# A change to a kernel

A Trainium2 kernel in raw Bass. Each change is traced through the code before it is run; then its result is given, and at the end why.

## The inputs

From the reference program:

~~~python
kernel_name = 'mk_seq_postln_d2_jaxref_r8_7d7fcf'
~~~

The reference program's inputs, by name, type and shape:

~~~text
L0_attn_x: float32 [8, 256, 128]
L0_attn_Wq: float32 [128, 128]
L0_attn_bq: float32 [128]
L0_attn_Wk: float32 [128, 128]
L0_attn_bk: float32 [128]
L0_attn_Wv: float32 [128, 128]
L0_attn_bv: float32 [128]
L0_attn_Wo: float32 [128, 128]
L0_attn_bo: float32 [128]
L0_ffn_Ws: float32 [128, 8]
L0_ffn_bs: float32 [8]
L0_ffn_W1: float32 [8, 128, 512]
L0_ffn_b1: float32 [8, 512]
L0_ffn_W2: float32 [8, 512, 128]
L0_ffn_b2: float32 [8, 128]
L1_attn_Wq: float32 [128, 128]
L1_attn_bq: float32 [128]
L1_attn_Wl: float32 [128, 32]
L1_attn_bl: float32 [32]
L1_attn_Wk: float32 [32, 128]
L1_attn_bk: float32 [128]
L1_attn_Wv: float32 [32, 128]
L1_attn_bv: float32 [128]
L1_attn_Wo: float32 [128, 128]
L1_attn_bo: float32 [128]
L1_ffn_keys: float32 [16, 128]
L1_ffn_w1: float32 [16, 512, 128]
L1_ffn_b1: float32 [16, 512]
L1_ffn_w2: float32 [16, 128, 512]
L1_ffn_b2: float32 [16, 128]
L1_ffn_rw: float32 [16, 128]
L1_ffn_rb: float32 [16]
~~~

## The kernel

This version passes the check below. Parts that the changes do not touch are left out, as marked.

~~~python
from contextlib import ExitStack
import numpy as np
import concourse.bass as bass
from concourse import mybir
F32 = mybir.dt.float32
F16 = mybir.dt.float16
BF16 = mybir.dt.bfloat16
I32 = mybir.dt.int32
ALU = mybir.AluOpType
ACT = mybir.ActivationFunctionType
AX = mybir.AxisListType
P = 128
TOK = 2048
NT = TOK // P
L = 256
NB = TOK // L
# ... lines 17 to 22 left out
SCALE = float(np.float32(1.0) / np.sqrt(np.float32(HD)))
EPS = 1e-5
E0, E1 = 8, 16
F = 512
NF = F // P
CAP = TOK // E0
TOPK = 4
LAT = 32
CH = 512
NROWS = [E0 * NT, E1 * NT]
KT = [n // P for n in NROWS]
NJT = [E0 * CAP // P, TOK * TOPK // P + E1]
DUMMY = TOK
ROWS = TOK
XW = [P + E0 + 1, P + 2 * E1]
EARLY = 12
TURN = [(0, 4), (4, 8), (8, 12), (12, 14), (14, 16)]
WB, W2AT = F, F + NF
WROW = W2AT + F
FIRST, LAST = -6, 4
PADT = 4
NBITS = 30
def soft_units(u):
    return {2: [0], 3: [1], 4: [2], 5: [3], 6: [4], 7: [5, 6], 8: [7], 9: [8], 10: [9], 11: [10, 11],
            12: [12], 13: [13], 14: [14], 15: [15]}.get(u, [])
def soft_units_alone(u):
    return soft_units(2) + soft_units(3) if u == 1 else soft_units(u + 2) if u > 1 else []
def program(nc, d):
    ctx = ExitStack()
    with ctx:
        def sb(name, shape, dt=F32):
            return ctx.enter_context(nc.sbuf_tensor(name, shape, dt))
        def sem(name):
            return ctx.enter_context(nc.semaphore(name))
        ident = sb("ident", [P, P])
        ident_h = sb("ident_h", [P, P], F16)
        tri = sb("tri", [P, P], BF16)
        ones_b = sb("ones_b", [P, P], BF16)
        ones = sb("ones", [P, P])
        bits = sb("bits", [P, NBITS // 2 * 4], I32)
        ropec = sb("ropec", [P, 2, HD])
# ... lines 64 to 79 stand in the diff
        rwT = sb("rwT", [P, E1])
        rb = sb("rb", [P, E1])
# ... lines 82 to 88 stand in the diff
        stats = sb("stats", [P, NT, 6])
        mv = sb("mv", [P, NT, 2])
        rstd = sb("rstd", [P, NT])
# ... lines 92 to 98 stand in the diff
        rt2 = sb("rt2", [P, 2, 2 * P])
        aug = [sb(f"aug{i}", [P, 2, 2 * H, HP], F16) for i in range(2)]
        vaug = [sb(f"vaug{i}", [P, 2, H, HP]) for i in range(2)]
        QT = [sb(f"QT{i}", [P, NJ, L], F16) for i in range(2)]
        KB = [sb(f"KB{i}", [P, NJ, 4, L], F16) for i in range(2)]
        QT2 = sb("QT2", [P, NJ, L], F16)
        mx = sb("mx", [P, 2, H])
        mneg = sb("mneg", [P, 2, H])
        prob = sb("prob", [P, 8, 2, L])
        OT = sb("OT", [P, 2, 2, L])
        rden = sb("rden", [P, 2, 16])
        on = sb("on", [P, 2, H, HD])
        oxT = sb("oxT", [P, L])
        lg = sb("lg", [P, NT, E1])
        pr = sb("pr", [P, NT, E1])
        pr0 = pr[:, :, :].rearrange("p t e -> p (t e)")[:, 0:P]
        prob_of = [pr0.rearrange("p (t e) -> p t e", e=E0), pr[:, :, :]]
        gate = sb("gate", [P, NT, 2 * E1])
        dest = gate[:, :, E1:2 * E1]
        row_base = sb("row_base", [P, NT])
        gtm = sb("gtm", [P, NT, E1])
        eqm = sb("eqm", [P, NT, E1])
        eqb = sb("eqb", [P, NT, E0], BF16)
        cum = [sb(f"cum{i}", [P, NT, E1 // 2 + E1]) for i in range(2)]
        cmp_ = sb("cmp", [P, NT, E1])
        score = cmp_[:, :, 0:E1]
        cnt = sb("cnt", [P, E0], BF16)
        prT = sb("prT", [P, P])
        passed = [sb(f"passed{c}", [P, P], BF16) for c in range(3)]
        same_col = sb("same_col", [P, P], BF16)
        col = sb("col", [P, NT])
        col2 = sb("col2", [P, NT])
        xsq = XB[:, :, :]
        xn2 = sb("xn2", [P, NT])
        top8 = sb("top8", [P, NT, 8])
        thr = sb("thr", [P, 1])
        warm = sb("warm", [P, 1])
        eps = sb("eps", [P, 1])
        thr_wide = sb("thr_wide", [P, P])
        cand = sb("cand", [P, 4])
        need = sb("need", [P, E0])
# ... lines 140 to 142 left out
        cuts = np.cumsum([0, 4 * W2AT, 4 * (P + 2 * E1)])
# ... lines 144 to 151 left out
        own_sum = Wflat[:, E0 * WROW:E0 * WROW + TOK].rearrange("p (t c) -> p t c", c=P)
# ... lines 153 to 162 left out
        before = sb("before", [P, P], BF16)
# ... lines 164 to 173 left out
        selz = sb("selz", [P, 1 + E1 * NT], BF16)
        nrow = sb("nrow", [P, 2], BF16)
        padi = sb("padi", [P, 2], I32)
        padb = sb("padb", [P, 2], BF16)
        lo = sb("lo", [P, 2])
        padp = sb("padp", [P, 2])
        lom = sb("lom", [P, 2, NJT[1]])
        RH = sb("RH", [P, 2, P + 1], F16)
        indj = sb("indj", [P, 2, NJT[1]], F16)
        ej_tab = sb("ej_tab", [P, NJT[1] + 2 * PADT], I32)
        gcol = sb("gcol", [P, 8])
        ind = sb("ind", [P, 2, 2, P], F16)
        hit = sb("hit", [P, 2, P])
        tok = sb("tok", [P, 2, 1])
        tpad = sb("tpad", [P, 2, 1])
        idx_g = sb("idx_g", [P, 4], I32)
        idx_s = sb("idx_s", [P, 8], I32)
        bank = [ctx.enter_context(nc.psum_tensor(f"bank{i}", [P, 512], F32)) for i in range(8)]
        half = [b[:, :].bitcast(F16) for b in bank]
        S1B, STB, OTB, M5, M6, M7 = (0, 1), (2, 3), 4, 5, 6, 7
        consts_in = sem("consts_in")
        weights_in = sem("weights_in")
        stream_in = sem("stream_in")
        bias_in = sem("bias_in")
        first_in = sem("first_in")
        x_in = sem("x_in")
        zeroed = sem("zeroed")
        xr_ready = [sem("xr_ready0"), sem("xr_ready1")]
        lat_done = sem("lat_done")
        lat_ready = sem("lat_ready")
        proj_done = sem("proj_done")
        qkv_ready = sem("qkv_ready")
        rope_step = sem("rope_step")
        split_step = sem("split_step")
        aug_ready = sem("aug_ready")
        vaug_ready = sem("vaug_ready")
        tq_done = sem("tq_done")
        tq_ready = sem("tq_ready")
        tk_done = sem("tk_done")
        kb_act = sem("kb_act")
        kb_dve = sem("kb_dve")
        bias_step = sem("bias_step")
        xb_ready = sem("xb_ready")
        s1_done = sem("s1_done")
        s1_used = sem("s1_used")
        m_step = sem("m_step")
        m_ready = sem("m_ready")
        tq2_done = sem("tq2_done")
        tq2_ready = sem("tq2_ready")
        st_done = sem("st_done")
        exp_done = sem("exp_done")
        av_done = sem("av_done")
        ot_ready = sem("ot_ready")
        bt_done = sem("bt_done")
        rden_ready = sem("rden_ready")
        on_ready = sem("on_ready")
        ox_done = sem("ox_done")
        ox_ready = sem("ox_ready")
        pj_done = sem("pj_done")
        y_ready = sem("y_ready")
        batch_stats = sem("batch_stats")
        var_ready = sem("var_ready")
        rstd_ready = sem("rstd_ready")
        scale_ready = sem("scale_ready")
        neg_ready = sem("neg_ready")
        tail_dve = sem("tail_dve")
        tail_pool = sem("tail_pool")
        turned = sem("turned")
        xt_ready = sem("xt_ready")
        br_ready = sem("br_ready")
        root_ready = sem("root_ready")
        shift_ready = sem("shift_ready")
        join_dve = sem("join_dve")
        join_act = sem("join_act")
        join_turned = sem("join_turned")
        join_xt = sem("join_xt")
        count_ready = sem("count_ready")
        wr_ready = sem("wr_ready")
        ksq_done = sem("ksq_done")
        lg_done = sem("lg_done")
        rstep = sem("rstep")
        lsh_ready = sem("lsh_ready")
        lexp_ready = sem("lexp_ready")
        xsq_ready = sem("xsq_ready")
# ... lines 258 to 311 left out
        def proj_bank(b, t):
            return bank[2 * b + t if isinstance(b, int) and b < 2 else M5]
        def latent_bank(b):
            return bank[OTB if isinstance(b, int) and b == 1 else M5]
# ... lines 316 to 354 left out
        def sum_buffer(j):
            e = j // (CAP // P)
            return 2 if e == E0 - 1 else e % 2
# ... lines 358 to 361 left out
        def rope(engine, lay, b, par):
# ... lines 363 to 367 left out
            cos = ropec[:, :, :].unsqueeze(2).to_broadcast([P, 2, n, HD])
            sin = ropes[:, :, :].unsqueeze(2).to_broadcast([P, 2, n, HD])
# ... lines 370 to 382 left out
        def build_aug(engine, lay, b, par):
# ... lines 384 to 392 left out
            one = ones[:, 0:HD].unsqueeze(1).unsqueeze(1).to_broadcast([P, H, 2, HD])
            for t in range(2):
# ... lines 395 to 398 left out
                qin = s4[:, t, 0:H, :].unsqueeze(2).to_broadcast([P, H, 2, HD])
                kin = s4[:, t, H:2 * H, :].unsqueeze(2).to_broadcast([P, H, 2, HD])
# ... lines 401 to 416 left out
        def _(sp):
            sp.dma_start(XT[:, 0:2 * L], d["xT"][:, 0:2 * L]).then_inc(stream_in, 16)
            sp.dma_start(wqkv0[:, :], d["wqkv0"]).then_inc(stream_in, 16)
            sp.dma_start(braw[:, :], d["braw"]).then_inc(bias_in, 16)
            sp.dma_start(ident[:, :], d["c_ident"]).then_inc(bias_in, 16)
# ... lines 422 to 424 left out
            sp.dma_start(XT[:, 2 * L:TOK], d["xT"][:, 2 * L:TOK]).then_inc(x_in, 16)
            for lay in range(2):
                sp.dma_start(bo[lay][:, :], d[f"bo{lay}"].to_broadcast([P, P])).then_inc(weights_in, 16)
                sp.dma_start(wo[lay][:, :], d[f"wo{lay}"]).then_inc(weights_in, 16)
            for dst, src in ((wq1, "wq1"), (wl1, "wl1"), (bl1, "bl1"), (wkv1, "wkv1"), (ws0, "ws0"),
                             (keysT, "keysT"), (rwT, "rwT"), (b2[0], "b2_0"), (b2[1], "b2_1")):
                sp.dma_start(dst[:], d[src]).then_inc(weights_in, 16)
            sp.dma_start(bs0[:, :], d["bs0"].to_broadcast([P, E0])).then_inc(weights_in, 16)
            sp.dma_start(rb[:, :], d["rb"].to_broadcast([P, E1])).then_inc(weights_in, 16)
# ... lines 434 to 446 left out
            def batch_in(lay, b, slot):
# ... lines 448 to 450 left out
                sp.dma_start(xr[:, slot, :], XT[:, bass.ds(b * L, L)]).then_inc(xr_ready[slot], 16)
            def batches_in(lay):
                n = (E0, E1)[lay] // (NB // 2)
# ... lines 454 to 474 left out
            def tokens_out(lay):
                E = (E0 + 1, 2 * E1)[lay]
# ... lines 477 to 514 left out
            def weights_ahead():
                sp.wait_ge(ej_ready, 2)
                sp.wait_ge(w_in, 48 * (E0 + E1))
# ... lines 518 to 526 left out
            sp.wait_ge(zeroed, 2)
            sp.dma_start(xs[1][TOK:TOK + 4 * P, :], d["c_blank"]).then_inc(scratch_in, 16)
            for n in range(3):
                sp.dma_start(runs(sums_d[n]), zero[:, 0:P].unsqueeze(1).to_broadcast([P, NT, P])).then_inc(scratch_in, 16)
# ... lines 531 to 544 left out
        def _(pool):
            nc.gpsimd.memset(ones[:, :], 1.0)
            nc.gpsimd.memset(zero[:, :], 0.0)
            nc.gpsimd.memset(ones_b[:, :], 1.0)
# ... lines 549 to 556 left out
            last.then_inc(zeroed, 1)
            pool.wait_ge(zeroed, 2)
            def build_vaug(lay, b, par):
# ... lines 560 to 565 left out
                one = ones[:, 0:HD].unsqueeze(1).unsqueeze(1).to_broadcast([P, 2, H, HD])
                nc.gpsimd.tensor_tensor(vaug[par][:, :, :, 0:HD], v, one, ALU.mult).then_inc(vaug_ready, 1)
            def stream_and_bias(lay):
                nc.gpsimd.tensor_tensor(XB[:, :, :], X[:, :, :], bo[lay][:, :].unsqueeze(1).to_broadcast([P, NT, P]),
# ... lines 570 to 629 left out
            def place_of_each_choice(n):
# ... lines 631 to 642 left out
                nc.gpsimd.tensor_tensor(dest[:, at, :], cum[0][:, at, Z:Z + E1],
                                        row_base[:, at].unsqueeze(2).to_broadcast([P, m, E1]),
# ... lines 645 to 680 left out
        def _(pe):
# ... lines 682 to 693 left out
            def st(lay, b, par, v):
# ... lines 695 to 704 left out
                for kt in range(2):
                    last = nc.tensor.matmul(st_bank(b, v)[:, L * kt:L * kt + L],
# ... lines 707 to 709 left out
            def av(lay, b, par, j, kt):
# ... lines 711 to 719 left out
                for q in range(4):
                    last = nc.tensor.matmul(bank[OTB][HP * q:HP * q + HP, L * (j % 2):L * (j % 2) + L],
# ... lines 722 to 725 left out
            def bt(lay, b, pair):
                g = b + NB * lay
                pe.wait_ge(ot_ready, 2 * g + pair + 1)
                for t in range(2):
                    for jj in range(2):
                        at = P * (2 * t + jj)
                        last = nc.tensor.transpose(bank[M7][:, at:at + P], OT[:, pair, jj, P * t:P * t + P], ident[:, :])
                last.then_inc(bt_done, 1)
            def pe_iteration(lay, i, par, mx_on, soft_on, front_on, tail_on):
                g = i + NB * lay
                nxt = 1 - par
                for u in range(16):
# ... lines 738 to 741 left out
                    if u == 1 and soft_on:
                        pe.wait_ge(m_ready, g)
                        for j in range(NJ):
                            for t in range(2):
                                last = nc.tensor.transpose(half[M5][:, L * j + P * t:L * j + P * t + P],
# ... lines 747 to 768 left out
                    if u == 6 and tail_on:
                        pe.wait_ge(on_ready, 2 * (g - 2) + 2)
                        for t in range(2):
                            last = nc.tensor.transpose(bank[M7][:, P * t:P * t + P], on[:, t, :, :], ident[:, :])
                        last.then_inc(ox_done, 1)
                    if u == 9 and tail_on:
                        pe.wait_ge(ox_ready, g - 1)
                        for t in range(2):
                            last = nc.tensor.matmul(bank[M7][:, P * t:P * t + P], oxT[:, P * t:P * t + P], wo[lay][:, :],
                                                    start=True, stop=True)
                        last.then_inc(pj_done, 1)
                    if isinstance(i, int) and i >= NB:
                        tail_turns(lay, i, u)
                    if u in (7, 8) and soft_on:
                        av(lay, i - 1, nxt, 0, u - 7)
                    if u in (10, 11) and soft_on:
                        av(lay, i - 1, nxt, 1, u - 10)
                    if u == 12 and front_on:
                        query_transposes(lay, i + 1, nxt)
                    if u == 13 and front_on:
                        key_transposes(lay, i + 1, nxt)
                    if u == 14 and soft_on:
                        if tail_on:
                            pe.wait_ge(y_ready, g - 1)
                        bt(lay, i - 1, 0)
                    if u in (14, 15) and soft_on:
                        av(lay, i - 1, nxt, 2, u - 14)
            def stream(b, par, at, n):
                if isinstance(b, int) and b < 2:
                    return XT[:, b * L + at:b * L + at + n]
                return xr[:, par, at:at + n]
            def xr_wait(lay, b, par):
                if not (isinstance(b, int) and b < 2):
                    pe.wait_ge(xr_ready[par], 8 * (b - par) + 8 * (NB - 2) * lay)
            def m5_read(b, g):
                if not (isinstance(b, int) and b < 2):
                    pe.wait_ge(tq_ready, g - 1)
                    if not (isinstance(b, int) and b <= 2):
                        pe.wait_ge(tq2_ready, 2 * (g - 2))
            def front_latent(lay, b, par):
# ... lines 809 to 815 stand in the diff
                if lay == 1:
                    if t == 0:
                        pe.wait_ge(lat_ready, b + 1)
                    if t == 1 and not (isinstance(b, int) and b < 2):
                        pe.wait_ge(qkv_ready, 2 * g + 1)
                    front_query(b, par, t)
                    front_latent_product(b, t)
                    return
                if t == 0:
                    xr_wait(lay, b, par)
                    m5_read(b, g)
                if t == 1 and not (isinstance(b, int) and b < 2):
# ... lines 828 to 839 stand in the diff
            def query_transposes(lay, b, par):
                g = b + NB * lay
                pe.wait_ge(aug_ready, g + 1)
                if not (isinstance(b, int) and b in (0, NB - 1)):
                    pe.wait_ge(qkv_ready, 2 * g + 4)
                for j in range(NJ):
                    for t in range(2):
                        last = nc.tensor.transpose(half[M5][:, L * j + P * t:L * j + P * t + P],
                                                   aug[par][:, t, 4 * j:4 * j + 4, :], ident_h[:, :])
                last.then_inc(tq_done, 1)
            def key_transposes(lay, b, par):
                g = b + NB * lay
                if not (isinstance(b, int) and b == 0):
                    pe.wait_ge(kb_act, 2 * g)
                    pe.wait_ge(kb_dve, 2 * g)
                for j in range(NJ):
                    for t in range(2):
                        last = nc.tensor.transpose(half[M6][:, L * j + P * t:L * j + P * t + P],
                                                   aug[par][:, t, H + 4 * j:H + 4 * j + 4, :], ident_h[:, :])
                last.then_inc(tk_done, 1)
            def tail_turn(lay, n):
                t0, t1 = TURN[n]
                if n == 0:
                    pe.wait_ge(tail_dve, 3 * lay + 1)
                    if lay == 1:
                        pe.wait_ge(br_ready, 1)
                elif n < 3:
                    pe.wait_ge(tail_pool, 2 * lay + n)
                else:
                    pe.wait_ge(tail_dve, 3 * lay + n - 1)
                wait_for(pe, xt_ready, 5 * lay + n)
                for t in range(t0, t1):
                    at = P * (t - t0)
                    last = nc.tensor.transpose(bank[M6][:, at:at + P], X[:, t, :], ident[:, :])
                last.then_inc(turned, 1)
            def tail_logits(lay, n):
                t0, t1 = TURN[n]
                w, E = (ws0, wr1)[lay], (E0, E1)[lay]
                pe.wait_ge(xt_ready, 5 * lay + n + 1)
# ... lines 879 to 904 left out
            def join_turn(c):
# ... lines 906 to 908 left out
                for t in range(4):
                    if t == join_by_vector(c):
                        pe.wait_ge(join_act, c + 1)
                    last = nc.tensor.transpose(bank[M7][:, P * t:P * t + P], X[:, 4 * c + t, :], ident[:, :])
                last.then_inc(join_turned, 1)
            def gate_bias(lay, E):
                pe.wait_ge(gate_ready, 2)
                for c in range(4):
                    for t in range(4):
                        last = nc.tensor.transpose(bank[c][0:E, P * t:P * t + P], gate[:, 4 * c + t, 0:E], ident[:, :])
                    last.then_inc(gt_done, 1)
                for c in range(4):
                    pe.wait_ge(gt_ready, c + 1)
                    for t in range(4):
                        last = nc.tensor.matmul(bank[c][:, P * t:P * t + P], gateT[0:E, P * (4 * c + t):P * (4 * c + t + 1)],
                                                b2[lay][:, :], start=True, stop=True)
                    last.then_inc(gb_done, 1)
            def slot_table(lay):
# ... lines 927 to 942 left out
                for k in range(K):
# ... lines 944 to 946 left out
                    if k == 1:
                        nc.tensor.matmul(bank[6][:, at], ones_b[:, :], nrow[:, 0:1], start=False, stop=False)
# ... lines 949 to 953 left out
                last.then_inc(lo_done, 1)
                pe.wait_ge(indj_ready, 1)
                for k in range(K):
                    last = nc.tensor.matmul(bank[6][:, P:P + NJT[lay]], dexp[:, k, :], indj[:, k, 0:NJT[lay]],
                                            start=(k == 0), stop=(k == K - 1))
                last.then_inc(ej_done, 1)
                pe.wait_ge(ej_ready, 2)
            pe_experts = [pe.alloc_register(f"pe_expert{i}") for i in range(4)]
            def slot_bank(base, q):
                return bank[base + q % 2][:, 0:P]
            def pe_slots(lay, j, s):
                k = j + NJT[0] * lay
                if is_tile(lay, j + 2):
                    q = (s + 2) % 4
                    pe.wait_ge(gathered[q], 4 * (k + 2 - q) + 16)
                    wait_for(pe, xsT_ready, k + 1)
                    nc.tensor.transpose(slot_bank(0, q), xg[:, q, 0:P], ident[:, :]).then_inc(tp_done, 1)
                if is_tile(lay, j):
                    pe.wait_ge(xsT_ready, k + 1)
                    if lay == 1:
                        pe.wait_ge(wc_in[s % 4], 4 * (j - s % 4) + 16)
                    wait_for(pe, gelu_done, k - 1)
                    for f in range(NF):
                        w1 = wc[:, s % 4, P * f:P * f + P] if lay else W[:, j // (CAP // P), P * f:P * f + P]
                        last = nc.tensor.matmul(bank[2 + s % 2][:, P * f:P * f + P], w1, xsT[:, s % 4, :],
                                                start=True, stop=True)
                    last.then_inc(h_done, 1)
                if is_tile(lay, j + 5):
                    q = (s + 5) % 2
                    pe.wait_ge(ind_ready, k + 6)
                    wait_for(pe, idx_ready, k + 4)
                    for c in range(KT[lay]):
                        last = nc.tensor.matmul(bank[4 + q][:, 0:P + 1], ind[:, q, c, :], RH[:, c, :], start=(c == 0),
                                                stop=(c == KT[lay] - 1))
                    last.then_inc(list_done, 1)
                if is_tile(lay, j - 2):
                    q = (s - 2) % 4
                    e = tile_expert(pe, lay, j, -2, s, pe_experts)
# ... lines 992 to 998 stand in the diff
                        w2 = W[:, bass.ds(e, 1), at] if lay else W[:, e, at]
                        last = nc.tensor.matmul(slot_bank(6, q), hid[:, q, f, :], w2, start=(lay == 1 and f == 0),
                                                stop=(f == NF - 1))
                    last.then_inc(eo_done, 1)
# ... lines 1003 to 1009 stand in the diff
                if lay == 0:
                    first_product(0, 0)
                    first_product(0, 1)
                    pe.wait_ge(zeroed, 2)
                    pe.wait_ge(bias_step, 7)
                    first_bias(0, 0)
                    first_bias(0, 1)
                    first_product(1, 0)
                    first_bias(1, 0)
                    first_product(1, 1)
                    first_bias(1, 1)
                    pe.wait_ge(first_in, 16 * N_FIRST)
                    query_transposes(lay, 0, 0)
                    key_transposes(lay, 0, 0)
                else:
                    join_turn(0)
                    pe.wait_ge(join_xt, 1)
                    front_latent(lay, 0, 0)
                    pe.wait_ge(bias_step, 14)
                    for t in range(2):
                        front_query(0, 0, t)
                    pe.wait_ge(lat_ready, 1)
                    for t in range(2):
                        front_latent_product(0, t)
                    front_latent(lay, 1, 1)
                    query_transposes(lay, 0, 0)
                    key_transposes(lay, 0, 0)
                    front_proj(lay, 1, 1, 0)
                pe_iteration(lay, 0, 0, True, False, True, False)
                pe_iteration(lay, 1, 1, True, True, True, False)
                if lay == 0:
                    pe.wait_ge(weights_in, 16 * N_WEIGHT)
                    pe.wait_ge(consts_in, 16 * N_CONST)
                with pe.Fori(1, NB // 2 - 1) as ih:
                    i = 2 * ih
                    pe_iteration(lay, i, 0, True, True, True, True)
                    pe_iteration(lay, i + 1, 1, True, True, True, True)
                pe_iteration(lay, NB - 2, 0, True, True, True, True)
# ... lines 1048 to 1052 left out
                if lay == 0:
                    pe.wait_ge(prob_ready, 2)
                    nc.tensor.transpose(bank[4][:, 0:P], pr0, ident[:, :]).then_inc(prob_turned, 1)
# ... lines 1056 to 1060 left out
                    nc.tensor.transpose(bank[4][:, 0:P], thr_wide[:, :], ident[:, :]).then_inc(thr_turned, 1)
                    pe.wait_ge(cnt_ready, NBITS // 2 + 1)
                    nc.tensor.matmul(bank[6][:, 0:E0], ones_b[:, :], cnt[:, 0:E0], start=True,
                                     stop=True).then_inc(count_done, 1)
                    pe.wait_ge(tie_ready, 1)
                    nc.tensor.matmul(bank[7][:, 0:NT * E0], tri[:, :], eqb[:, :, :], start=True, stop=False)
                    for before_by in range(1, NT):
                        last = nc.tensor.matmul(bank[7][:, E0 * before_by:NT * E0], ones_b[:, :],
# ... lines 1069 to 1071 left out
                pe.wait_ge(w_in, 48 * (E0 + E1 * lay))
# ... lines 1073 to 1076 left out
        def _(act):
            def act_iteration(lay, i, par, mx_on, soft_on, front_on, tail_on):
                g = i + NB * lay
                nxt = 1 - par
                for u in range(16):
                    if u == 1 and soft_on:
                        for part in range(2):
# ... lines 1084 to 1087 left out
                            nc.scalar.copy(QT2[:, at, :], half[M5][:, 2 * L * part:2 * L * part + 2 * L])\
# ... lines 1089 to 1117 left out
                    if u == 7 and tail_on:
                        act.wait_ge(ox_done, g - 1)
                        nc.scalar.copy(oxT[:, :], bank[M7][:, 0:L]).then_inc(ox_ready, 1)
# ... lines 1121 to 1132 left out
            def lat_evac(b):
# ... lines 1134 to 1136 left out
                nc.scalar.activation(latT[0:LAT, :], latent_bank(b)[0:LAT, 0:L], ACT.Identity,
                                     bias=bl1[:, 0:1]).then_inc(lat_ready, 1)
            def keys_evac(lay, b, par, pair):
# ... lines 1140 to 1143 left out
                for q in range(2):
                    rows, js = slice(HP * q, HP * q + HP), slice(2 * pair, 2 * pair + 2)
                    last = nc.scalar.copy(KB[par][rows, js, q, :],
                                          half[M6][rows, 2 * L * pair:2 * L * pair + 2 * L].rearrange(
                                              "p (j k) -> p j k", j=2))
                last.then_inc(kb_act, 1)
            def front_evac(lay, b, par, t):
# ... lines 1151 to 1158 left out
                nc.scalar.copy(qk_of(lay, par)[:, t, :], proj_bank(b, t)[:, 0:2 * P])
                nc.scalar.copy(vraw[par][:, t, :], proj_bank(b, t)[:, 2 * P:3 * P]).then_inc(qkv_ready, 1)
# ... lines 1161 to 1206 left out
            act.wait_ge(zeroed, 2)
            table_for(ACT.Exp)
            for lay in range(2):
# ... lines 1210 to 1240 left out
                E = (E0, E1)[lay]
# ... lines 1242 to 1244 left out
                if lay == 0:
                    act.wait_ge(prob_ready, 2)
                    nc.scalar.copy(gate[:, :, 0:E0], prob_of[0]).then_inc(gate_ready, 1)
                table_for((ACT.Gelu_apprx_tanh, ACT.Gelu)[lay])
                act.wait_ge(w_in, 48 * (E0 + E1 * lay))
# ... lines 1250 to 1260 left out
        def _(dve):
# ... lines 1262 to 1308 left out
            def keys_evac(lay, b, par, pair):
# ... lines 1310 to 1313 left out
                for q in range(2, 4):
                    rows, js = slice(HP * q, HP * q + HP), slice(2 * pair, 2 * pair + 2)
                    last = nc.vector.tensor_copy(KB[par][rows, js, q, :],
                                                 half[M6][rows, 2 * L * pair:2 * L * pair + 2 * L].rearrange(
# ... lines 1318 to 1325 left out
            def norm(lay, b, pair):
# ... lines 1327 to 1333 left out
                for t in range(2):
                    last = nc.vector.tensor_tensor(on[:, t, 8 * pair:8 * pair + 8, :], o[:, 8 * t:8 * t + 8, 0:HD],
                                                   rden[:, pair, 8 * t:8 * t + 8].unsqueeze(2).to_broadcast([P, 8, HD]),
# ... lines 1337 to 1407 left out
            def bc(ap, m, E):
                return ap.unsqueeze(2).to_broadcast([P, m, E])
            def soft_logits(n):
                at, m = (slice(0, EARLY), slice(EARLY, NT))[n], (EARLY, NT - EARLY)[n]
                lgv = lg[:, at, 0:E0]
                dve.wait_ge(lg_done, n + 1)
                raw = (bank[M5], bank[2])[n][:, 0:m * E0].rearrange("p (t e) -> p t e", e=E0)
                step(nc.vector.tensor_tensor(lgv, raw, bs0[:, :].unsqueeze(1).to_broadcast([P, m, E0]), ALU.add))
                step(nc.vector.tensor_reduce(col[:, at], lgv, AX.X, ALU.max))
                nc.vector.tensor_tensor(lgv, lgv, bc(col[:, at], m, E0), ALU.subtract).then_inc(lsh_ready, 1)
            def soft_scaled(n):
# ... lines 1419 to 1423 left out
                nc.vector.tensor_tensor(prv, prv, bc(col2[:, at], m, E0), ALU.mult).then_inc(prob_ready, 1)
            def select_first_layer():
                E = E0
# ... lines 1427 to 1434 left out
                for n in range(NBITS // 2):
                    step(nc.vector.tensor_tensor(cand[:, :].bitcast(I32), thr[:, 0:1].bitcast(I32).to_broadcast([P, 4]),
# ... lines 1437 to 1446 left out
                nc.vector.tensor_copy(thr_wide[:, :], thr[:, 0:1].to_broadcast([P, P])).then_inc(thr_ready, 1)
                dve.wait_ge(thr_turned, 1)
                tb = bank[4][:, 0:E].unsqueeze(1).to_broadcast([P, NT, E])
# ... lines 1450 to 1458 left out
                step(nc.vector.tensor_tensor(cmp_[:, :, 0:E], rank, need[:, :].unsqueeze(1).to_broadcast([P, NT, E]),
# ... lines 1460 to 1466 left out
            def choice_scores(n):
# ... lines 1468 to 1471 left out
                step(nc.vector.tensor_tensor(sc, raw, br1[:, :].unsqueeze(1).to_broadcast([P, m, E1]), ALU.add))
# ... lines 1473 to 1585 left out
            def slot_table(lay):
# ... lines 1587 to 1591 left out
                if lay == 0:
# ... lines 1593 to 1596 left out
                    nc.vector.tensor_tensor(lom[:, 0, 0:J], lo[:, 0:1].to_broadcast([P, J]), tile_at[:, 0:J],
# ... lines 1598 to 1607 left out
                step(nc.vector.tensor_tensor(lom[:, 0:K, 0:J], lo[:, 0:K].unsqueeze(2).to_broadcast([P, K, J]),
                                             tile_at[:, 0:J].unsqueeze(1).to_broadcast([P, K, J]), ALU.subtract))
# ... lines 1610 to 1617 left out
            def dve_slots(lay, j, s):
                k = j + NJT[0] * lay
                if is_tile(lay, j + 4):
                    q, at = s % 2, bass.ds(j + 4, 1)
                    dve.wait_ge(list_done, k + 5)
                    nc.vector.tensor_scalar(hit[:, q, :], bank[4 + q][:, 0:P], slot_at[:, at], bank[4 + q][:, P:P + 1],
                                            ALU.is_le, ALU.add, accum_out=tok[:, q, :]).then_inc(lstep, 1)
                    if lay == 0:
                        dve.wait_ge(lstep, k + 5)
                        nc.vector.tensor_copy(idx_g[:, s % 4:s % 4 + 1], tok[:, q, :]).then_inc(idx_ready, 1)
                    else:
                        done = NJT[0] + 2 * (j + 4)
                        dve.wait_ge(lstep, done + 1)
                        nc.vector.scalar_tensor_tensor(out=tpad[:, q, :], in0=tok[:, q, :], scalar=float(DUMMY),
                                                       in1=pcol[:, s % 4:s % 4 + 1], op0=ALU.is_ge,
                                                       op1=ALU.mult).then_inc(lstep, 1)
                        dve.wait_ge(lstep, done + 2)
                        nc.vector.tensor_tensor(idx_g[:, s % 4:s % 4 + 1], tok[:, q, :], tpad[:, q, :],
                                                ALU.add).then_inc(idx_ready, 1)
                if is_tile(lay, j + 6):
                    q = s % 2
                    wait_for(dve, list_done, k + 5)
                    for c in range(KT[lay]):
                        last = nc.vector.tensor_scalar(ind[:, q, c, :], slot_in[:, :],
                                                       lom[:, c, bass.ds(j + 6, 1)], None, ALU.is_ge)
                    last.then_inc(ind_ready, 1)
                if is_tile(lay, j + 2):
                    q, q8 = (s + 2) % 4, (s + 2) % 8
                    e = tile_expert(dve, lay, j, 2, s, dve_experts)
                    dve.wait_ge(gathered[q], 4 * (k + 2 - q) + 16)
                    landed(dve, k - 6, q)
                    to = bass.ds(e + P + E1, 1) if lay else slice(P + E0, P + E0 + 1)
                    nc.vector.tensor_copy(idx_s[:, q8:q8 + 1], xg[:, q, to])
                    wait_for(dve, yo_ready, k - 5)
                    nc.vector.tensor_copy(gcol[:, q8:q8 + 1], xg[:, q, bass.ds(e + P, 1)]).then_inc(gcol_ready, 1)
                if lay == 1 and isinstance(j, int) and j == 3:
                    count_tiles()
            nc.vector.memset(selz[:, 0:1], 0.0)
# ... lines 1656 to 1661 stand in the diff
                dve.wait_ge(bias_step, n)
            def bias_split(at, done):
                bias_next(nc.vector.tensor_copy(bpart[0][:, at], braw[:, at]), done + 1)
                bias_next(nc.vector.tensor_tensor(brest[:, at], braw[:, at], bpart[0][:, at], ALU.subtract), done + 2)
                bias_next(nc.vector.tensor_copy(bpart[1][:, at], brest[:, at]), done + 3)
# ... lines 1667 to 1673 stand in the diff
            bias_split(slice(0, 3 * P), 0)
            dve.wait_ge(first_in, 16 * N_FIRST)
            dve.wait_ge(zeroed, 2)
            for lay in range(2):
                if lay == 0:
                    rope(dve, lay, 0, 0)
                    build_aug(dve, lay, 0, 0)
                q_evac(lay, 0, 0)
                keys_evac(lay, 0, 0, 0)
                keys_evac(lay, 0, 0, 1)
                dve_iteration(lay, 0, 0, True, False, True, False)
                dve_iteration(lay, 1, 1, True, True, True, False)
                dve.wait_ge(xb_ready, lay + 1)
                with dve.Fori(1, NB // 2 - 1) as ih:
                    i = 2 * ih
                    dve_iteration(lay, i, 0, True, True, True, True)
                    dve_iteration(lay, i + 1, 1, True, True, True, True)
                dve_iteration(lay, NB - 2, 0, True, True, True, True)
                dve_iteration(lay, NB - 1, 1, True, True, False, True)
                if lay == 0:
                    dve.wait_ge(weights_in, 16 * N_WEIGHT)
                    dve.wait_ge(consts_in, 16 * N_CONST)
                    nc.vector.tensor_tensor(ksq[:, :], keysT[:, :], keysT[:, :], ALU.mult).then_inc(wr_ready, 1)
                    nc.vector.scalar_tensor_tensor(out=wr1[:, :], in0=keysT[:, :], scalar=2.0, in1=rwT[:, :],
                                                   op0=ALU.mult, op1=ALU.add).then_inc(wr_ready, 1)
                dve_iteration(lay, NB, 0, False, True, False, True)
                dve_iteration(lay, NB + 1, 1, False, False, False, True)
                if lay == 0:
                    select_first_layer()
                else:
                    select_second_layer()
                slot_table(lay)
                slot_steps(lay, dve, lambda j, s: dve_slots(lay, j, s))
                if lay == 0:
                    layers_joined()
                else:
                    choices_summed()
def shape_constants():
    inv = (np.float32(1.0) / np.float32(10000.0) ** (np.arange(0, HD, 2, dtype=np.float32) / np.float32(HD))).astype(np.float32)
    ang = np.arange(L, dtype=np.float32)[:, None] * inv[None, :]
    cos, sin = np.cos(ang).astype(np.float32), np.sin(ang).astype(np.float32)
    lay = lambda a: np.ascontiguousarray(a.reshape(2, P, HD).transpose(1, 0, 2))
    low = 1 << np.arange(NBITS - 2, -1, -2)
    bit = np.stack([low, 2 * low, 3 * low, 0 * low], 1).reshape(-1).astype(np.int32)
    wide = lambda v: np.tile(v.astype(np.float32)[None, :], (P, 1))
    rows = np.arange(E1 * NT)
    first = (rows % NT == 0) & (rows > 0)
    return {
        "c_ident": np.eye(P, dtype=np.float32),
        "c_ident_h": np.eye(P, dtype=np.float16),
        "c_slot_in": wide(np.arange(P)).astype(np.float16),
        "c_tile_at": wide(P * np.arange(NJT[1])),
        "c_slot_at": wide(P * np.arange(NJT[1])) + np.arange(P, dtype=np.float32)[:, None],
        "c_row_base": (NT * np.arange(P)[:, None] + np.arange(NT)[None, :] - TOK).astype(np.float32),
        "c_blank": np.concatenate([np.zeros((4 * P, P + E1)), np.tile(TOPK * TOK + np.arange(4 * P)[:, None], (1, E1))],
                                  1).astype(np.float32),
        "c_pcol": (np.arange(P)[:, None] + P * np.arange(4)[None, :]).astype(np.float32),
        "c_dtok": np.ascontiguousarray(np.where(first, -P * (NT - 1), np.where(rows > 0, P, 0)).astype(np.float32).reshape(2, P).T),
        "c_dexp": np.ascontiguousarray(np.repeat(first.astype(np.float16).reshape(2, P).T[:, :, None], P, axis=2)),
        "c_bits": np.tile(bit[None, :], (P, 1)),
        "c_ropec": lay(np.concatenate([cos, cos], 1)),
        "c_ropes": lay(np.concatenate([-sin, sin], 1)),
    }
def kernel(**inputs):
    import ml_dtypes
    import concourse.bacc as _bacc
    from concourse.bass_utils import run_bass_kernel_spmd as _run
    a = {k: np.asarray(v) for k, v in inputs.items()}
    x = a["L0_attn_x"].reshape(TOK, P)
    row = lambda v: v.reshape(1, -1)
    arrays = {
        "x": x, "xT": x.T,
        "wqkv0": np.concatenate([a["L0_attn_Wq"].T, a["L0_attn_Wk"].T, a["L0_attn_Wv"].T], 1),
        "braw": np.repeat(row(np.concatenate([a["L0_attn_bq"], a["L0_attn_bk"], a["L0_attn_bv"], a["L1_attn_bq"]])),
                          3, axis=0),
# ... lines 1749 to 1764 stand in the diff
    k, r = np.arange(P)[:, None], np.arange(P)[None, :]
    zero, one = np.zeros((P, 1)), np.ones((P, 1))
    flags = {
        "tri": k <= r, "triX": np.concatenate([k <= r, one], 1), "triC": np.concatenate([k > r, zero], 1),
        "same_e": k // NT == r // NT, "same_col": k % E0 == r % E0, "before": k < r, "pad_before": (k % NT == 0) & (k // NT < r // NT),
        "first_row": (k % NT == 0) & (r >= 0), "shift": (k == r - 1) & (r % NT == 0), "cross": (k == P - 1) & (r == 0),
    }
    for name, v in flags.items():
        consts["c_" + name] = v.astype(ml_dtypes.bfloat16)
    arrays.update(consts)
    nc = _bacc.Bacc("TRN2", target_bir_lowering=False, num_devices=1)
    d = {}
    for name, v in arrays.items():
        d[name] = nc.dram_tensor("in_" + name, v.shape, mybir.dt.from_np(v.dtype), kind="ExternalInput").ap()
    d["xs0"] = nc.dram_tensor("xs0", (ROWS, XW[0]), F32, kind="Internal").ap()
    d["xs1"] = nc.dram_tensor("xs1", (TOK + 4 * P, XW[1]), F32, kind="Internal").ap()
    for par in range(3):
        d[f"sum0{par}"] = nc.dram_tensor(f"sum0{par}", (ROWS, P), F32, kind="Internal").ap()
    d["parts"] = nc.dram_tensor("parts", (TOPK * TOK + 4 * P, P), F32, kind="Internal").ap()
    d["out"] = nc.dram_tensor("out", (TOK, P), F32, kind="ExternalOutput").ap()
    program(nc, d)
    r = _run(nc, [{"in_" + k: v for k, v in arrays.items()}], core_ids=[0])
    return np.asarray(r.results[0]["out"]).reshape(NB, L, P)
~~~

## The check

Each version is built for the chip and then run in the instruction-level simulator with its race detector on. The run must end, and the outputs must be finite and agree with the reference within bounds. A version can fail by a data race, a semaphore race, a deadlock, NaN or inf, wrong values, a read of memory that it has not written, or a refusal by the build. The simulator fills memory that was never written with NaN and refuses most reads of bytes that still belong to an earlier tile.

## Change 1, to the kernel above

~~~diff
--- before.py
+++ after.py
@@ -64,16 +64,16 @@
         ropes = sb("ropes", [P, 2, HD])
         wqkv0 = sb("wqkv0", [P, 3 * P])
         braw = sb("braw", [3, 4 * P])
-        bsplit = sb("bsplit", [3, 4 * P], BF16)
+        bsplit = sb("bsplit", [P, 4 * P], BF16)
         bpart = [sb(f"bpart{i}", [3, 4 * P], BF16) for i in range(3)]
         brest = sb("brest", [3, 4 * P])
         wo = [sb("wo0", [P, P]), sb("wo1", [P, P])]
         bo = [sb("bo0", [P, P]), sb("bo1", [P, P])]
         XB = sb("XB", [P, NT, P])
         wq1 = sb("wq1", [P, P])
-        wl1 = sb("wl1", [P, LAT])
+        wl1 = sb("wl1", [P, P])
         bl1 = sb("bl1", [LAT, 1])
-        wkv1 = sb("wkv1", [LAT + 1, 2 * P])
+        wkv1 = sb("wkv1", [P, 2 * P])
         ws0 = sb("ws0", [P, E0])
         bs0 = sb("bs0", [P, E0])
         keysT = sb("keysT", [P, E1])
@@ -82,7 +82,7 @@
         wr1 = sb("wr1", [P, E1])
         ksq = sb("ksq", [P, E1])
         br1 = sb("br1", [P, E1])
-        b2 = [sb("b2_0", [E0, P]), sb("b2_1", [E1, P])]
+        b2 = [sb("b2_0", [P, P]), sb("b2_1", [E1, P])]
         X = sb("X", [P, NT, P])
         XT = sb("XT", [P, TOK])
         Y = sb("Y", [P, NT, P])
@@ -92,7 +92,7 @@
         nmr = sb("nmr", [P, NT])
         mhalf = sb("mhalf", [P, NT])
         xr = sb("xr", [P, 2, L])
-        latT = sb("latT", [LAT + 1, L])
+        latT = sb("latT", [P, L])
         qk = sb("qk", [P, 2, 2 * P])
         vraw = [sb(f"vraw{i}", [P, 2, P]) for i in range(2)]
         rt1 = sb("rt1", [P, 2, 2 * P])
@@ -809,7 +809,7 @@
                 g = b + NB * lay
                 xr_wait(lay, b, par)
                 m5_read(b, g)
-                nc.tensor.matmul(latent_bank(b)[0:LAT, 0:L], wl1[:, :], stream(b, par, 0, L), start=True,
+                nc.tensor.matmul(latent_bank(b)[:, 0:L], wl1[:, :], stream(b, par, 0, L), start=True,
                                  stop=True).then_inc(lat_done, 1)
             def front_proj(lay, b, par, t):
                 g = b + NB * lay
@@ -828,12 +828,12 @@
                     pe.wait_ge(qkv_ready, 2 * g + 1)
                 out = proj_bank(b, t)
                 nc.tensor.matmul(out[:, 0:3 * P], stream(b, par, P * t, P), wqkv0[:, :], start=True, stop=False)
-                nc.tensor.matmul(out[:, 0:3 * P], ones_b[0:3, :], bsplit[:, 0:3 * P], start=False,
+                nc.tensor.matmul(out[:, 0:3 * P], ones_b[:, :], bsplit[:, 0:3 * P], start=False,
                                  stop=True).then_inc(proj_done, 1)
             def front_query(b, par, t):
                 out = proj_bank(b, t)
                 nc.tensor.matmul(out[:, 0:P], stream(b, par, P * t, P), wq1[:, :], start=True, stop=False)
-                nc.tensor.matmul(out[:, 0:P], ones_b[0:3, :], bsplit[:, 3 * P:4 * P], start=False, stop=True)
+                nc.tensor.matmul(out[:, 0:P], ones_b[:, :], bsplit[:, 3 * P:4 * P], start=False, stop=True)
             def front_latent_product(b, t):
                 nc.tensor.matmul(proj_bank(b, t)[:, P:3 * P], latT[:, P * t:P * t + P], wkv1[:, :], start=True,
                                  stop=True).then_inc(proj_done, 1)
@@ -992,7 +992,7 @@
                     pe.wait_ge(gelu_done, k - 1)
                     wait_for(pe, yo_ready, k - 3)
                     if lay == 0:
-                        nc.tensor.matmul(slot_bank(6, q), ident[0:E0, e:e + 1].to_broadcast([E0, P]), b2[0][:, :],
+                        nc.tensor.matmul(slot_bank(6, q), ident[:, e:e + 1].to_broadcast([P, P]), b2[0][:, :],
                                          start=True, stop=False)
                     for f in range(NF):
                         at = slice(W2AT + P * f, W2AT + P * f + P)
@@ -1003,7 +1003,7 @@
             def first_product(b, t):
                 nc.tensor.matmul(proj_bank(b, t)[:, 0:3 * P], stream(b, b, P * t, P), wqkv0[:, :], start=True, stop=False)
             def first_bias(b, t):
-                nc.tensor.matmul(proj_bank(b, t)[:, 0:3 * P], ones_b[0:3, :], bsplit[:, 0:3 * P], start=False,
+                nc.tensor.matmul(proj_bank(b, t)[:, 0:3 * P], ones_b[:, :], bsplit[:, 0:3 * P], start=False,
                                  stop=True).then_inc(proj_done, 1)
             pe.wait_ge(stream_in, 32)
             for lay in range(2):
@@ -1656,6 +1656,8 @@
             nc.vector.memset(eps[:, :], EPS)
             for i in range(2):
                 nc.vector.memset(cum[i][:, :, 0:E1 // 2], 0.0)
+            nc.vector.memset(bsplit[:, :], 0.0)
+            nc.vector.memset(latT[:, :], 0.0)
             nc.vector.memset(latT[LAT:LAT + 1, :], 1.0).then_inc(zeroed, 1)
             def bias_next(ins, n):
                 ins.then_inc(bias_step, 1)
@@ -1667,7 +1669,7 @@
                 bias_next(nc.vector.tensor_tensor(bpart[2][:, at], brest[:, at], bpart[1][:, at], ALU.subtract), done + 4)
                 bias_next(nc.vector.tensor_scalar(brest[:, at], bpart[0][:, at], ident[0:3, 0:1], None, ALU.mult), done + 5)
                 for r in range(1, 3):
-                    out = bsplit if r == 2 else brest
+                    out = bsplit[0:3, :] if r == 2 else brest
                     bias_next(nc.vector.scalar_tensor_tensor(out=out[:, at], in0=bpart[r][:, at], scalar=ident[0:3, r:r + 1],
                                                              in1=brest[:, at], op0=ALU.mult, op1=ALU.add), done + 5 + r)
             dve.wait_ge(bias_in, 32)
@@ -1749,16 +1751,17 @@
         "wo0": a["L0_attn_Wo"].T, "bo0": row(a["L0_attn_bo"]),
         "wo1": a["L1_attn_Wo"], "bo1": row(a["L1_attn_bo"]),
         "wq1": a["L1_attn_Wq"],
-        "wl1": a["L1_attn_Wl"], "bl1": a["L1_attn_bl"].reshape(LAT, 1),
+        "wl1": np.concatenate([a["L1_attn_Wl"], np.zeros((P, P - LAT), np.float32)], 1), "bl1": a["L1_attn_bl"].reshape(LAT, 1),
         "wkv1": np.concatenate([np.concatenate([a["L1_attn_Wk"], a["L1_attn_Wv"]], 1),
-                                row(np.concatenate([a["L1_attn_bk"], a["L1_attn_bv"]]))], 0),
+                                row(np.concatenate([a["L1_attn_bk"], a["L1_attn_bv"]])),
+                                np.zeros((P - LAT - 1, 2 * P), np.float32)], 0),
         "ws0": a["L0_ffn_Ws"], "bs0": row(a["L0_ffn_bs"]),
         "keysT": a["L1_ffn_keys"].T, "rwT": a["L1_ffn_rw"].T, "rb": row(a["L1_ffn_rb"]),
         "w1_0": a["L0_ffn_W1"], "w2_0": a["L0_ffn_W2"],
         "w1_1": a["L1_ffn_w1"].transpose(0, 2, 1), "w2_1": a["L1_ffn_w2"].transpose(0, 2, 1),
         "b1_0": a["L0_ffn_b1"].reshape(E0, NF, P).transpose(0, 2, 1),
         "b1_1": a["L1_ffn_b1"].reshape(E1, NF, P).transpose(0, 2, 1),
-        "b2_0": a["L0_ffn_b2"], "b2_1": a["L1_ffn_b2"],
+        "b2_0": np.concatenate([a["L0_ffn_b2"], np.zeros((P - E0, P), np.float32)], 0), "b2_1": a["L1_ffn_b2"],
     }
     arrays = {k: np.ascontiguousarray(v) for k, v in arrays.items()}
     consts = shape_constants()
~~~

### Trace

1. Hunks in order.
- Allocations: `bsplit` goes from 3 to 128 partitions, `wl1` from `[128, 32]` to `[128, 128]`, `wkv1` from 33 to 128 partitions.
- `b2_0` goes from 8 to 128 partitions.
- `latT` goes from 33 to 128 partitions.
- `front_latent`: output `latent_bank(b)[:, 0:L]` (bank 5, or bank 4 for b = 1) instead of rows 0:32.
- `front_proj`, `front_query`, `first_bias`: `ones_b[:, :]` against 128 rows of `bsplit`.
- `pe_slots`, layer 0: the bias product contracts over 128 rows of `ident` and `b2[0]`.
- DVE prologue: memsets of `bsplit` and `latT` before the memset of row 32 that increments `zeroed`.
- `bias_split`: the last write goes to `bsplit[0:3, :]`.
- Host: zero padding for `wl1`, `wkv1`, `b2_0`.

2. Space. Fewer partitions still reserve the same bytes on all 128, so only the free sizes count. `bsplit` stays at 1024 B, `wkv1` at 1024 B, `b2_0` at 512 B and `latT` at 1024 B. `wl1` rises from 128 B to 512 B. Growth is 384 B per partition; the full total cannot be formed because several allocations are left out.

3. Host shapes. `wl1`: 32 + 96 columns = 128, matching `[128, 128]`. `wkv1`: 32 + 1 + 95 rows = 128, by 256 columns. `b2_0`: 8 + 120 = 128 rows. The zeros in `wl1` and `wkv1` are explicitly float32; in `b2_0`, `np.zeros((P - E0, P), np.float32)` also. The DRAM tensors take their shapes from the arrays, and `sp.dma_start(dst[:], d[src])` names whole tensors, so shapes agree. The number of DMAs is the same, so `N_WEIGHT` still fits.

4. Who writes the new rows of `bsplit`? `nc.vector.memset(bsplit[:, :], 0.0)` writes all 128 rows and 512 columns. Rows 0:3 are then written by `out = bsplit[0:3, :] if r == 2`, sliced `[:, at]`: `[3, 384]` for the first call, matching `bpart[r][:, at]` and `brest[:, at]`. The other branch keeps `brest`. `done + 5 + r` gives 6 and 7, so the counts 7 and 14 remain.

5. Could the PE read `bsplit` rows 3:128 before the memset? In layer 0 the PE runs `pe.wait_ge(zeroed, 2)` and `pe.wait_ge(bias_step, 7)` before `first_bias(0, 0)`. `zeroed` reaches 2 only with one increment from Pool and one from DVE; DVE's is on the last memset, behind the new ones in a strict FIFO queue. Later users (`front_proj`, `front_query`) follow on the same PE queue, and layer 1 also waits `bias_step` 14. The read is ordered.

6. Values of that product. `ones_b` is set to 1.0 on all partitions by Pool, which also precedes `zeroed`. The sum is three split parts plus 125 rows of 1.0 × 0.0: finite and unchanged. Both operands are bf16 and both start at partition 0.

7. DVE neighbours: is `latT[:, :]` = 0 followed by `latT[LAT:LAT + 1, :]` = 1 with no wait a hazard? Both are writes of one engine, in program order, and neither reads the other. The Trainium skill's Vector engine page warns about read-after-write without a semaphore, which this is not. The same page holds an instruction whose output starts in another quadrant than the last output: partition 0 is quadrant 0 and partition 32 is quadrant 1, so the second memset starts after the first has finished. Row 32 ends at 1.0 on the modelled machine.

8. The `bsplit` memset against the later `bsplit[0:3]` write: in between stand that held memset, the wait on `bias_in` 32, and six bias steps each followed by `dve.wait_ge(bias_step, n)`. The memset lies earlier in the FIFO than instructions whose completion was awaited. It cannot erase the split bias.

9. `latT` across engines. ACT writes `latT[0:LAT, :]` in `lat_evac`, after `act.wait_ge(zeroed, 2)` at its start, so the zero write precedes it. The PE reads all 128 rows in `front_latent_product` after `lat_ready`: rows 0:32 latent, row 32 ones, rows 33:128 zeros. `wkv1` has zeros in rows 33:128, so 0 × 0 is added. No uninitialised row takes part.

10. The riskier place: `latent_bank(b)[:, 0:L]` now covers four quadrants of bank 5 rather than one. Could another engine still be reading quadrants 1 to 3? Apart from ACT's read of the latent itself, the printed reads of bank 5 are those of the projections `out[:, 0:3 * P]`, read as `proj_bank(b, t)[:, ...]`; of the transposes into `half[M5][:, ...]`, with ACT's `half[M5][:, 2 * L * part:...]` reading all partitions; and the layer-end reads of `bank[M5][:, 0:m * E0]` and `bank[4 + q][:, 0:P]`. Each such read includes quadrant 0 in the same instruction, so an order that protects quadrant 0 protects the rest.

11. Numbers for that order. `m5_read` for b = 3, layer 1 has g = 11: `tq_ready` ≥ 10 and `tq2_ready` ≥ 18. The latter is two copies each for nine batches, whole instructions over 128 partitions. For b = 7, g = 15: 14 and 26. For b = 0 and 1 no such wait exists, but the banks' preceding printed readers also span quadrant 0. The exact place of `front_latent` in an iteration is in left-out lines; its quadrant-0 write at the same columns has not moved.

12. Does the latent write destroy live data? Live projection or transpose data in bank 5 occupies rows 0:32 as well, so nothing lives only in the upper rows. For b = 1, bank 4 is used before the layer-1 attention products; those write all quadrants with q from 0 to 3 afterwards on the same PE queue. The `start=True` clearing widens equally, with no open group confined to upper quadrants shown. ACT reads rows 0:32 only; the rest are zeros, overwritten by `front_query` and `front_latent_product`, whose t = 0 calls follow `lat_ready` `b + 1`.

13. `b2[0]`: `ident[:, e:e + 1].to_broadcast([P, P])` is one column repeated, K = 128. It selects row e < 8; rows 8:128 of `b2_0` are zeros and contribute 0. Weights were awaited with `weights_in` in layer 0. Would `gate_bias` meet the new shape? It uses `b2[lay]` with `gateT[0:E]`; its call is left out. Layer 0 already has its bias in `pe_slots`, while layer 1 starts its group at f = 0 without one, so the shape there is `b2[1]`, still 16 rows.

14. Weighing: no certain fault. The riskiest access is the widened latent output in bank 5, closed by `m5_read` and by every earlier printed reader already including quadrant 0; next is the back-to-back `latT` memset, closed by FIFO and the quadrant change. Small doubt remains over the unseen space total and how a detector treats same-engine writes. The forecast is a pass.

Verdict before the run: it passes the check (chance of passing: 87 in 100).

### Result

The version failed with a data race.

~~~text
RaceCondition: Single-core race (core 0)
WRITE(latT) without proper synchronization with prior op WRITE(latT) which is DVE instruction #6, but this WRITE is only synchronized with DVE instructions through #0.
Prior Instruction I-7661 : DVE Memset out=[dt.float32@latT_set:[[256, 128], [1, 256]]] mode=Const constant=0 
Current Instruction I-7662 : DVE Memset out=[dt.float32@latT_set+8192:[[256, 1], [1, 256]]] mode=Const constant=1065353216  update:S[zeroed]++1
~~~

## Trying a fix

The message sets two DVE memsets of `latT` against each other. I-7661, DVE instruction #6, writes constant 0 to all 128 partitions; I-7662 writes 1065353216, the bits of 1.0, to one partition at offset 8192. A row is 256 × 4 = 1024 B only in bytes; in elements 32 × 256 = 8192, so it is row `LAT`. The later write is synchronized only through #0. The added `nc.vector.memset(latT[:, :], 0.0)` set this off: queue order, and the held start claimed in step 7, are no semaphore wait. The repair must order these writes or remove their overlap. One memset to 1.0 removes it: ACT overwrites rows 0:32, row 32 needs ones, and rows 33:128 meet zero rows of `wkv1`. The `bsplit` overlap is already separated by `bias_step` waits.

~~~diff
--- before.py
+++ after.py
@@ -1658,6 +1658,5 @@
                 nc.vector.memset(cum[i][:, :, 0:E1 // 2], 0.0)
             nc.vector.memset(bsplit[:, :], 0.0)
-            nc.vector.memset(latT[:, :], 0.0)
-            nc.vector.memset(latT[LAT:LAT + 1, :], 1.0).then_inc(zeroed, 1)
+            nc.vector.memset(latT[:, :], 1.0).then_inc(zeroed, 1)
             def bias_next(ins, n):
                 ins.then_inc(bias_step, 1)
~~~

`latT` now has one initial write, and ACT waits `zeroed` 2 before replacing rows 0:32. The DVE increment remains single, so that count is unchanged. Rows 33:128 contribute 1.0 × 0.0, which is finite and exact. No storage or semaphore is added. The hidden risks are the `bsplit` overlap, ordered by awaited later DVE steps, and the wider latent output, whose preceding readers are partly in left-out lines. Both look covered, so a pass is expected. Chance of passing: 90 in 100.

The patched version passed the check.

The pass confirms that a single write of 1.0 removes the `latT` overlap, and that the `bsplit` pair and the widened latent output raise no fault in this check; the patched version was not run on a chip. It cures the fault and gives up no overlap and no widened operand. Rows 33:128 now hold ones, so they rely on the zero rows of `wkv1`. The forecast said that some readers stand in left-out lines.

## Why change 1 failed

By the check's message, program order on the Vector engine does not order two overlapping writes; a wait or an explicit drain must. Before the change the prologue wrote only row 32, so no pair existed. On a chip, the Trainium skill's Vector engine page would hold the second memset, whose output starts in another quadrant, until the first finished. That is a model without a vendor document, and chip behaviour was not run.

The trace in hindsight. Step 7 went wrong. It quoted the right pair but closed it with "Both are writes of one engine, in program order, and neither reads the other." It assumed that the check accepts write-after-write on one queue, and let the quadrant hold, which describes the chip, speak for the check. The code gave a hint: `bias_next` follows every increment with `dve.wait_ge(bias_step, n)` on the same engine. Step 14 repeats the error with "closed by FIFO and the quadrant change".

Step 8 rests on more than queue position: later DVE instructions whose `bias_step` completions are awaited stand between the `bsplit` memset and the `bsplit[0:3, :]` write. The patched version kept that pair as it was, and the check accepted it.

Step 12 is also wrong, harmlessly, for b = 0 and 1: there `proj_bank` gives banks 0 to 3, so `front_query` does not overwrite the latent bank, and for b = 0 `front_query(0, 0, t)` is issued before `pe.wait_ge(lat_ready, 1)`. The numbers of steps 2 and 11 hold.

To carry over. When a raw Bass change adds a whole-buffer memset before a narrower write of the same buffer on the same engine, look for an explicit drain or for a wait between them that proves the first write complete, such as one on an increment of the first write or of a later compute instruction of that engine: the race detector here rejects two overlapping Vector engine writes with no such wait or drain between them, even where the chip model would hold the second.
